# Ordering of the shared a0 split semaphore between VectorE and GpSimd in the four-layer conditional residual kernel

A Trainium2 kernel in raw Bass, reviewed for correctness before it was run.

## The reference

~~~python
import numpy as np
import jax
import jax.numpy as jnp
def _softmax(x, axis=-1):
    return jax.nn.softmax(x, axis=axis)
def _gelu(x):
    return jax.nn.gelu(x, approximate=True)
def _silu(x):
    return jax.nn.silu(x)
def _sigmoid(x):
    return jax.nn.sigmoid(x)
def _layernorm(x, axis=-1, eps=1e-05):
    m = jnp.mean(x, axis=axis, keepdims=True)
    v = jnp.var(x, axis=axis, keepdims=True)
    return (x - m) / jnp.sqrt(v + eps)
def _scatter_add(tgt, idx, src, axis=0):
    return tgt.at[idx].add(src)
def _segment_sum(src, seg, n):
    return jax.ops.segment_sum(src, seg, n)
kernel_name = 'mk_cond_resid_d4_seqx_r2_4bebe5'
def setup_inputs(seed: int=0):
    np.random.seed(seed)
    _w = jnp.asarray
    def _rec_inputs():
        import jax
        import jax.numpy as jnp
        _rk = jax.random.key(seed)
        x = -0.000125 + 0.9999 * jax.random.normal(jax.random.fold_in(_rk, 1), (32, 128, 2048), jnp.float32)
        _lenS = 128 - jax.random.randint(jax.random.fold_in(_rk, 7), (32,), 0, max(1, 128 // 4) + 1, jnp.int32)
        _lenS2 = 128 - jax.random.randint(jax.random.fold_in(_rk, 8), (32,), 0, max(1, 128 // 4) + 1, jnp.int32)
        cond_128 = 0.0061147 + 1.02565 * jax.random.normal(jax.random.fold_in(_rk, 11), (32, 128), jnp.float32)
        fside_S_0 = -0.022604 + 0.987366 * jax.random.normal(jax.random.fold_in(_rk, 12), (128,), jnp.float32)
        return (x, cond_128, fside_S_0)
    x, cond_128, fside_S_0 = _rec_inputs()
    def _L0_cond_setup():
        import jax, jax.numpy as jnp
        import numpy as np
        K = 8
        T = 1.0
        D_EMBD = 128
        IN_C = 128
        OUT_C = 128
        BS = 32
        H = 2048
        HID = 128
        key = jax.random.key(seed)
        ks = jax.random.split(key, 10)
        s = lambda fan_in: 1.0 / np.sqrt(fan_in)
        return {'x': jax.random.normal(ks[0], (BS, IN_C, H), dtype=jnp.float32), 'embedding': jax.random.normal(ks[1], (BS, D_EMBD), dtype=jnp.float32), 'W0': jax.random.normal(ks[2], (D_EMBD, HID), dtype=jnp.float32) * s(D_EMBD), 'b0': jnp.zeros((HID,), dtype=jnp.float32), 'W1': jax.random.normal(ks[3], (HID, HID), dtype=jnp.float32) * s(HID), 'b1': jnp.zeros((HID,), dtype=jnp.float32), 'W2': jax.random.normal(ks[4], (HID, K), dtype=jnp.float32) * s(HID), 'b2': jnp.zeros((K,), dtype=jnp.float32), 'weight': jax.random.normal(ks[5], (K, OUT_C, IN_C, 1), dtype=jnp.float32) * s(IN_C), 'bias_k': jax.random.normal(ks[6], (K, OUT_C), dtype=jnp.float32) * 0.1}
    _L0_cond_all = _L0_cond_setup()
    _L0_cond_in = {k: v for k, v in _L0_cond_all.items() if k in ('W0', 'b0', 'W1', 'b1', 'W2', 'b2', 'weight', 'bias_k')}
    del _L0_cond_all
    def _L1_cond_setup():
        import jax, jax.numpy as jnp
        import numpy as np
        from jax import lax
        N, C_IN, L = (32, 128, 2048)
        C_OUT, K, GROUPS = (128, 9, 4)
        C_DIM, PAD, STRIDE = (128, 4, 1)
        key = jax.random.key(seed)
        k1, k2, k3, k4, k5 = jax.random.split(key, 5)
        x = jax.random.normal(k1, (N, C_IN, L), dtype=jnp.float32)
        c = jax.random.normal(k2, (N, C_DIM), dtype=jnp.float32)
        weight = jax.random.normal(k3, (C_OUT, C_IN // GROUPS, K), dtype=jnp.float32)
        c_weight = jax.random.normal(k4, (C_OUT, C_DIM), dtype=jnp.float32)
        bias = jax.random.normal(k5, (C_OUT,), dtype=jnp.float32)
        return {'x': x, 'c': c, 'weight': weight, 'c_weight': c_weight, 'bias': bias}
    _L1_cond_all = _L1_cond_setup()
    _L1_cond_in = {k: v for k, v in _L1_cond_all.items() if k in ('weight', 'c_weight')}
    del _L1_cond_all
    def _L2_cond_setup():
        import jax, jax.numpy as jnp
        import numpy as np
        K = 8
        T = 1.0
        D_EMBD = 128
        IN_C = 128
        OUT_C = 128
        BS = 32
        H = 2048
        HID = 128
        key = jax.random.key(seed)
        ks = jax.random.split(key, 10)
        s = lambda fan_in: 1.0 / np.sqrt(fan_in)
        return {'x': jax.random.normal(ks[0], (BS, IN_C, H), dtype=jnp.float32), 'embedding': jax.random.normal(ks[1], (BS, D_EMBD), dtype=jnp.float32), 'W0': jax.random.normal(ks[2], (D_EMBD, HID), dtype=jnp.float32) * s(D_EMBD), 'b0': jnp.zeros((HID,), dtype=jnp.float32), 'W1': jax.random.normal(ks[3], (HID, HID), dtype=jnp.float32) * s(HID), 'b1': jnp.zeros((HID,), dtype=jnp.float32), 'W2': jax.random.normal(ks[4], (HID, K), dtype=jnp.float32) * s(HID), 'b2': jnp.zeros((K,), dtype=jnp.float32), 'weight': jax.random.normal(ks[5], (K, OUT_C, IN_C, 1), dtype=jnp.float32) * s(IN_C), 'bias_k': jax.random.normal(ks[6], (K, OUT_C), dtype=jnp.float32) * 0.1}
    _L2_cond_all = _L2_cond_setup()
    _L2_cond_in = {k: v for k, v in _L2_cond_all.items() if k in ('W0', 'b0', 'W1', 'b1', 'W2', 'b2', 'weight', 'bias_k')}
    del _L2_cond_all
    def _L3_cond_setup():
        import jax, jax.numpy as jnp
        import numpy as np
        K = 8
        T = 1.0
        D_EMBD = 128
        IN_C = 128
        OUT_C = 128
        BS = 32
        H = 2048
        HID = 128
        key = jax.random.key(seed)
        ks = jax.random.split(key, 10)
        s = lambda fan_in: 1.0 / np.sqrt(fan_in)
        return {'x': jax.random.normal(ks[0], (BS, IN_C, H), dtype=jnp.float32), 'embedding': jax.random.normal(ks[1], (BS, D_EMBD), dtype=jnp.float32), 'W0': jax.random.normal(ks[2], (D_EMBD, HID), dtype=jnp.float32) * s(D_EMBD), 'b0': jnp.zeros((HID,), dtype=jnp.float32), 'W1': jax.random.normal(ks[3], (HID, HID), dtype=jnp.float32) * s(HID), 'b1': jnp.zeros((HID,), dtype=jnp.float32), 'W2': jax.random.normal(ks[4], (HID, K), dtype=jnp.float32) * s(HID), 'b2': jnp.zeros((K,), dtype=jnp.float32), 'weight': jax.random.normal(ks[5], (K, OUT_C, IN_C, 1), dtype=jnp.float32) * s(IN_C), 'bias_k': jax.random.normal(ks[6], (K, OUT_C), dtype=jnp.float32) * 0.1}
    _L3_cond_all = _L3_cond_setup()
    _L3_cond_in = {k: v for k, v in _L3_cond_all.items() if k in ('W0', 'b0', 'W1', 'b1', 'W2', 'b2', 'weight', 'bias_k')}
    del _L3_cond_all
    return {'x': x, 'cond_128': cond_128, 'fside_S_0': fside_S_0, 'L0_cond_W0': _L0_cond_in['W0'], 'L0_cond_b0': _L0_cond_in['b0'], 'L0_cond_W1': _L0_cond_in['W1'], 'L0_cond_b1': _L0_cond_in['b1'], 'L0_cond_W2': _L0_cond_in['W2'], 'L0_cond_b2': _L0_cond_in['b2'], 'L0_cond_weight': _L0_cond_in['weight'], 'L0_cond_bias_k': _L0_cond_in['bias_k'], 'L1_cond_weight': _L1_cond_in['weight'], 'L1_cond_c_weight': _L1_cond_in['c_weight'], 'L2_cond_W0': _L2_cond_in['W0'], 'L2_cond_b0': _L2_cond_in['b0'], 'L2_cond_W1': _L2_cond_in['W1'], 'L2_cond_b1': _L2_cond_in['b1'], 'L2_cond_W2': _L2_cond_in['W2'], 'L2_cond_b2': _L2_cond_in['b2'], 'L2_cond_weight': _L2_cond_in['weight'], 'L2_cond_bias_k': _L2_cond_in['bias_k'], 'L3_cond_W0': _L3_cond_in['W0'], 'L3_cond_b0': _L3_cond_in['b0'], 'L3_cond_W1': _L3_cond_in['W1'], 'L3_cond_b1': _L3_cond_in['b1'], 'L3_cond_W2': _L3_cond_in['W2'], 'L3_cond_b2': _L3_cond_in['b2'], 'L3_cond_weight': _L3_cond_in['weight'], 'L3_cond_bias_k': _L3_cond_in['bias_k']}
def reference(x, cond_128, fside_S_0, L0_cond_W0, L0_cond_b0, L0_cond_W1, L0_cond_b1, L0_cond_W2, L0_cond_b2, L0_cond_weight, L0_cond_bias_k, L1_cond_weight, L1_cond_c_weight, L2_cond_W0, L2_cond_b0, L2_cond_W1, L2_cond_b1, L2_cond_W2, L2_cond_b2, L2_cond_weight, L2_cond_bias_k, L3_cond_W0, L3_cond_b0, L3_cond_W1, L3_cond_b1, L3_cond_W2, L3_cond_b2, L3_cond_weight, L3_cond_bias_k):
    import jax
    import jax.numpy as jnp
    def _L0_cond_ref(x, embedding, W0, b0, W1, b1, W2, b2, weight, bias_k):
        import jax, jax.numpy as jnp
        import numpy as np
        K = 8
        T = 1.0
        D_EMBD = 128
        IN_C = 128
        OUT_C = 128
        BS = 32
        H = 2048
        HID = 128
        h = jax.nn.gelu(embedding @ W0 + b0, approximate=False)
        h = jax.nn.gelu(h @ W1 + b1, approximate=False)
        att = jax.nn.softmax((h @ W2 + b2) / T, axis=-1)
        agg_w = jnp.einsum('bk,koi->boi', att, weight[..., 0])
        agg_b = att @ bias_k
        out = jnp.einsum('boi,bih->boh', agg_w, x) + agg_b[:, :, None]
        return out
    def _L1_cond_ref(x, c, weight, c_weight, bias):
        import jax, jax.numpy as jnp
        import numpy as np
        from jax import lax
        N, C_IN, L = (32, 128, 2048)
        C_OUT, K, GROUPS = (128, 9, 4)
        C_DIM, PAD, STRIDE = (128, 4, 1)
        out = lax.conv_general_dilated(x, weight, window_strides=(STRIDE,), padding=[(PAD, PAD)], dimension_numbers=('NCH', 'OIH', 'NCH'), feature_group_count=GROUPS)
        ctx = jnp.einsum('nd,od->no', c, c_weight)
        out = out + ctx[:, :, None] + bias[None, :, None]
        return out
    def _L2_cond_ref(x, embedding, W0, b0, W1, b1, W2, b2, weight, bias_k):
        import jax, jax.numpy as jnp
        import numpy as np
        K = 8
        T = 1.0
        D_EMBD = 128
        IN_C = 128
        OUT_C = 128
        BS = 32
        H = 2048
        HID = 128
        h = jax.nn.gelu(embedding @ W0 + b0, approximate=False)
        h = jax.nn.gelu(h @ W1 + b1, approximate=False)
        att = jax.nn.softmax((h @ W2 + b2) / T, axis=-1)
        agg_w = jnp.einsum('bk,koi->boi', att, weight[..., 0])
        agg_b = att @ bias_k
        out = jnp.einsum('boi,bih->boh', agg_w, x) + agg_b[:, :, None]
        return out
    def _L3_cond_ref(x, embedding, W0, b0, W1, b1, W2, b2, weight, bias_k):
        import jax, jax.numpy as jnp
        import numpy as np
        K = 8
        T = 1.0
        D_EMBD = 128
        IN_C = 128
        OUT_C = 128
        BS = 32
        H = 2048
        HID = 128
        h = jax.nn.gelu(embedding @ W0 + b0, approximate=False)
        h = jax.nn.gelu(h @ W1 + b1, approximate=False)
        att = jax.nn.softmax((h @ W2 + b2) / T, axis=-1)
        agg_w = jnp.einsum('bk,koi->boi', att, weight[..., 0])
        agg_b = att @ bias_k
        out = jnp.einsum('boi,bih->boh', agg_w, x) + agg_b[:, :, None]
        return out
    x = x + _L0_cond_ref(x, cond_128, L0_cond_W0, L0_cond_b0, L0_cond_W1, L0_cond_b1, L0_cond_W2, L0_cond_b2, L0_cond_weight, L0_cond_bias_k)
    x = x + _L1_cond_ref(x, cond_128, L1_cond_weight, L1_cond_c_weight, fside_S_0)
    x = x + _L2_cond_ref(x, cond_128, L2_cond_W0, L2_cond_b0, L2_cond_W1, L2_cond_b1, L2_cond_W2, L2_cond_b2, L2_cond_weight, L2_cond_bias_k)
    x = x + _L3_cond_ref(x, cond_128, L3_cond_W0, L3_cond_b0, L3_cond_W1, L3_cond_b1, L3_cond_W2, L3_cond_b2, L3_cond_weight, L3_cond_bias_k)
    return x
_drawn_inputs = setup_inputs
def setup_inputs(seed=0):
    import zlib
    import numpy as np
    out = dict(_drawn_inputs(seed))
    spreads = {'L0_cond_b0': (0.0, 0.728),
     'L0_cond_b1': (0.0, 0.447),
     'L0_cond_b2': (0.0, 0.416),
     'L2_cond_b0': (0.0, 0.747),
     'L2_cond_b1': (0.0, 0.385),
     'L2_cond_b2': (0.0, 0.44),
     'L3_cond_b0': (0.0, 0.613),
     'L3_cond_b1': (0.0, 0.398),
     'L3_cond_b2': (0.0, 0.311)}
    factors = {'L2_cond_bias_k': 36.771, 'L3_cond_bias_k': 40.863}
    for name, (base, spread) in spreads.items():
        noise = np.random.default_rng([zlib.crc32(name.encode()), seed]).standard_normal(out[name].shape)
        drawn = base * np.exp(spread * noise) if base else spread * noise
        out[name] = jnp.asarray(drawn.astype(out[name].dtype))
    for name, factor in factors.items():
        out[name] = (out[name] * factor).astype(out[name].dtype)
    return out
~~~

## The kernel before

This version failed with a semaphore race:

~~~text
SemaphoreRace: DVE (I-9548) waits for semaphore $155 a0_split >= 3, which can be met by DVE (I-9546) (incremented it to 3) and also by Pool (I-9187) (incremented it to 4): on hardware the wait may pass after either.
~~~

~~~python
from contextlib import ExitStack
import concourse.bass as bass
from concourse import mybir
F32 = mybir.dt.float32
F32R = mybir.dt.float32r
ALU = mybir.AluOpType
ACT = mybir.ActivationFunctionType
AX_X = mybir.AxisListType.X
P = 128
B = 32
L = 2048
K = 8
PH = 4
G = 4
CG = P // G
T = L // PH
TAPS = 9
SHIFTS = 3
TAPMATS = SHIFTS * PH
NL = 3
OG = 16
NOG = P // OG
MIXES = NL * NOG
NETS = (range(0, 1), range(1, NL))
MIXES_AHEAD = 3
DMA = 16
PAIR = 2
HALVES = 2
PER = PH // HALVES
REP_DMAS = G * PH
YBUFS = 4
N_COND, N_W0, N_B0, N_B1 = 0, B, B + NL * P, B + NL * P + NL
N_W1 = N_B1 + NL
N_W2 = N_W1 + NL * P
NET_COLS = N_W2 + NL * K
EARLY_MIXES = 11
PARTS = ((0, 0, range(11, 14)), (0, 1, range(14, 18)), (1, 0, range(18, MIXES)))
def rows(g):
    return slice(CG * g, CG * (g + 1))
def wait(eng, semaphore, value):
    if value > 0:
        eng.wait_ge(semaphore, value)
def cond_resid_kernel(nc, x, net, b2, consts, mix, bias, conv, c_weight, w3, out):
    with ExitStack() as ctx:
        def sb(name, shape, dt=F32):
            return ctx.enter_context(nc.sbuf_tensor(name, shape, dt))
        def sem(name):
            return ctx.enter_context(nc.semaphore(name))
        def two(name, shape, dt=F32):
            return [sb(f"{name}{j}", shape, dt) for j in range(2)]
        x_sb = two("x_sb", [P, PH, T])
        x_hi = two("x_hi", [P, PER, T], F32R)
        x_lo = two("x_lo", [P, PER, T], F32R)
        x1_hi = two("x1_hi", [P, PH, T + 2], F32R)
        x1_lo = two("x1_lo", [P, PH, T + 2], F32R)
        x2_hi = two("x2_hi", [P, G, T], F32R)
        x2_lo = two("x2_lo", [P, G, T], F32R)
        y_all = sb("y_all", [P, YBUFS, PER, T])
        a0_hi = two("a0_hi", [P, P], F32R)
        a0_lo = two("a0_lo", [P, P], F32R)
        m_hi = two("m_hi", [P, G, P], F32R)
        m_lo = two("m_lo", [P, G, P], F32R)
        m_rep = sb("m_rep", [P, 2, PAIR, G, P])
        a0_all = sb("a0_all", [P, B, P])
        m_all = sb("m_all", [P, B, P])
        conv_hi = sb("conv_hi", [P, TAPMATS, P], F32R)
        conv_lo = sb("conv_lo", [P, TAPMATS, P], F32R)
        c0_all = sb("c0_all", [P, B])
        d_all = sb("d_all", [P, B, G])
        e_all = sb("e_all", [P, B])
        consts_sb = sb("consts_sb", [P, P + OG + G + CG])
        eye_sb, mask_sb = consts_sb[:, 0:P], consts_sb[:, P:P + OG]
        fside_sb, eye32_sb = consts_sb[:, P + OG:P + OG + G], consts_sb[:, P + OG + G:]
        conv_f = sb("conv_f", [P, TAPMATS, P])
        cw_sb = sb("cw_sb", [P, G, P])
        a3_all = sb("a3_all", [P, B, P])
        b2_sb = sb("b2_sb", [1, NL * K])
        bias_sb = sb("bias_sb", [K, NL, P])
        att3_sb = sb("att3_sb", [P, B])
        ones_sb = sb("ones_sb", [1, B])
        hid0 = sb("hid0", [P, NL, B])
        hid1 = sb("hid1", [P, NL, B])
        lmax = sb("lmax", [B, NL])
        lsub = sb("lsub", [B, NL, K])
        lexp = sb("lexp", [B, NL, K])
        lsum = sb("lsum", [B, NL])
        linv = sb("linv", [B, NL])
        att = sb("att", [B, NL, K, OG])
        att_hi = sb("att_hi", [P, NL, B], F32R)
        att_lo = sb("att_lo", [P, NL, B])
        att_t = sb("att_t", [K, NL, B])
        c2_att = sb("c2_att", [P, NOG, B])
        def by_og(flat, at):
            return flat[:, at:at + NOG * P].rearrange("p (g m) -> p g m", g=NOG)
        m_flat = m_all[:].rearrange("p n m -> p (n m)")
        mix_f = [by_og(m_flat, NOG * P * n) for n in range(NL)]
        bias2_rows = by_og(m_flat, NOG * P * NL)[0:K]
        rep_flat = m_rep[:].rearrange("p s k g m -> p (s k g m)")
        net_sb = rep_flat[:, 0:NET_COLS]
        w3_sb = by_og(rep_flat, NOG * P)
        x2_flat = [[b[:].rearrange("p g t -> p (g t)") for b in pair] for pair in (x2_hi, x2_lo)]
        mix_parts = [[by_og(x2_flat[half][n // 2], NOG * P * (n % 2)) for half in range(2)] for n in range(NL)]
        def by_batch(flat, at):
            return flat[:, at:at + B * OG].rearrange("p (b o) -> p b o", b=B)
        spread = [[by_batch(b[:].rearrange("p j m -> p (j m)"), 0) for b in (conv_hi, conv_lo)]]
        spread += [[by_batch(x2_flat[half][1], NOG * P + B * OG * n) for half in range(2)] for n in range(NL - 1)]
        a23_all = [y_all[:].rearrange("p s q t -> p (s q t)").rearrange("p (n m) -> p n m", n=B), a3_all]
        cond_sb = net_sb[:, N_COND:N_COND + B]
        w0_sb = net_sb[:, N_W0:N_W0 + NL * P].rearrange("p (n m) -> p n m", n=NL)
        w1_sb = net_sb[:, N_W1:N_W1 + NL * P].rearrange("p (n m) -> p n m", n=NL)
        w2_sb = net_sb[:, N_W2:N_W2 + NL * K].rearrange("p (n k) -> p n k", n=NL)
        b0_sb, b1_sb = net_sb[:, N_B0:N_B0 + NL], net_sb[:, N_B1:N_B1 + NL]
        def banks(name, n):
            return ctx.enter_context(nc.psum_tensor(name, [P, n, T], F32))
        cv_ps = banks("cv_ps", G)
        l0_ps = banks("l0_ps", 2)
        y_ps = banks("y_ps", 2)
        net_loaded = sem("net_loaded")
        net2_loaded = sem("net2_loaded")
        consts_loaded = sem("consts_loaded")
        mix_loaded = [sem(f"mix_loaded{n}") for n in range(NL)]
        bias_loaded = sem("bias_loaded")
        conv_loaded = sem("conv_loaded")
        e_loaded = sem("e_loaded")
        x_loaded = [sem(f"x_loaded{j}") for j in range(2)]
        x_first = [sem(f"x_first{j}") for j in range(2)]
        rep_loaded = [sem(f"rep_loaded{j}") for j in range(2)]
        stored = [sem(f"stored{j}") for j in range(YBUFS)]
        ones_set = sem("ones_set")
        chain = sem("chain")
        pool_chain = sem("pool_chain")
        h_made = [sem(f"h{n}_made") for n in range(2)]
        gelus = [sem(f"gelus{n}") for n in range(2)]
        logits_made = sem("logits_made")
        logits_less_max = sem("logits_less_max")
        exp_done = sem("exp_done")
        att_ready = sem("att_ready")
        att_made = sem("att_made")
        att_split = sem("att_split")
        att3_ready = sem("att3_ready")
        att_t_made = sem("att_t_made")
        att_t_ready = sem("att_t_ready")
        spread_hi = [sem(f"spread_hi{n}") for n in range(NL)]
        spread_lo = [sem(f"spread_lo{n}") for n in range(NL)]
        mix_split = [sem(f"mix_split{n}") for n in range(NL)]
        mix_made = sem("mix_made")
        mix_out = sem("mix_out")
        c_made = sem("c_made")
        bias_out = sem("bias_out")
        c2_att_ready = sem("c2_att_ready")
        e_made = sem("e_made")
        e_out = sem("e_out")
        m_made = sem("m_made")
        m_out = sem("m_out")
        zero_cols = sem("zero_cols")
        conv_split = sem("conv_split")
        a0_split = sem("a0_split")
        m_split = sem("m_split")
        x_hi_done = sem("x_hi_done")
        x_lo_done = sem("x_lo_done")
        l0_done = sem("l0_done")
        x1_hi_done = sem("x1_hi_done")
        x1_lo_done = sem("x1_lo_done")
        conv_done = sem("conv_done")
        x2_hi_done = sem("x2_hi_done")
        x2_lo_done = sem("x2_lo_done")
        y_done = sem("y_done")
        y_out = sem("y_out")
        prep_ps = [cv_ps[:, 2, :], cv_ps[:, 3, :], cv_ps[:, 0, :], cv_ps[:, 1, :]]
        RING = len(prep_ps)
        h_ps = [[cv_ps[:, h, 0:B]] + [y_ps[:, h, B * n:B * (n + 1)] for n in range(NL - 1)] for h in range(2)]
        logits_ps = [cv_ps[0:B, 2, 0:K].rearrange("b (n k) -> b n k", k=K),
                     y_ps[0:B, 0, 128:128 + (NL - 1) * K].rearrange("b (n k) -> b n k", k=K)]
        d_ps = y_ps[:, 1, 96:96 + G * B].rearrange("p (g n) -> p g n", g=G)
        c2_ps = y_ps[:, 1, 256:256 + NOG * B].rearrange("p (g n) -> p g n", g=NOG)
        c0_ps, e_ps = y_ps[:, 0, 256:256 + B], y_ps[:, 0, 256 + B:256 + 2 * B]
        att_ps = [l0_ps[:, 0, 0:B], l0_ps[:, 1, 0:B], l0_ps[:, 1, B:2 * B]]
        block = ctx.enter_context(nc.Block())
        @block.sync
        def _(sp):
            def load_half(n, h):
                sp.dma_start(x_sb[n % 2][:, PER * h:PER * (h + 1)],
                             x[n, :, PER * h:PER * (h + 1), :]).then_inc(x_first[h], DMA)
            def load(n):
                wait(sp, x_lo_done, HALVES * (n - 1))
                sp.dma_start(x_sb[n % 2][:], x[n]).then_inc(x_loaded[n % 2], DMA)
            def replicate(pair, phases):
                if pair >= B // PAIR:
                    return
                sp.wait_ge(m_out, pair + 1)
                wait(sp, m_split, 2 * PAIR * (pair - 1))
                for p in phases:
                    for g in range(G):
                        sp.dma_start(m_rep[rows(p), pair % 2, :, g, :],
                                     m_all[rows(g), PAIR * pair:PAIR * (pair + 1), :]).then_inc(
                                         rep_loaded[pair % 2], DMA)
            def store(n, h):
                k = HALVES * n + h
                sp.wait_ge(y_out, PH * n + PER * (h + 1))
                sp.dma_start(out[n, :, PER * h:PER * (h + 1), :], y_all[:, k % YBUFS]).then_inc(stored[k % YBUFS], DMA)
            sp.dma_start(net_sb[:, :N_W1], net[:, :N_W1]).then_inc(net_loaded, DMA)
            sp.dma_start(net_sb[:, N_W1:], net[:, N_W1:]).then_inc(net2_loaded, DMA)
            sp.dma_start(b2_sb[:], b2).then_inc(net2_loaded, DMA)
            sp.dma_start(consts_sb[:], consts).then_inc(consts_loaded, DMA)
            sp.dma_start(mix_f[0], mix[:, 0]).then_inc(mix_loaded[0], DMA)
            sp.dma_start(cw_sb[:], c_weight).then_inc(bias_loaded, DMA)
            sp.dma_start(bias_sb[:], bias[:, :NL * P].rearrange("k (n m) -> k n m", n=NL)).then_inc(bias_loaded, DMA)
            load_half(0, 0)
            for n in range(1, NL):
                sp.dma_start(mix_f[n], mix[:, n]).then_inc(mix_loaded[n], DMA)
            load_half(0, 1)
            sp.dma_start(bias2_rows, bias[:, NL * P:].rearrange("k (g m) -> k g m", g=NOG)).then_inc(e_loaded, DMA)
            sp.dma_start(w3_sb, w3).then_inc(e_loaded, DMA)
            sp.dma_start(conv_f[:], conv).then_inc(conv_loaded, DMA)
            load(1)
            load(2)
            sp.wait_ge(e_made, 1)
            sp.wait_ge(bias_out, 2)
            replicate(0, range(PH))
            for n in range(B + 2):
                if n + 3 < B:
                    load(n + 3)
                pair, part = (n + 2) // 2, range(PER * (n % 2), PER * (n % 2 + 1))
                replicate(pair, part[:1])
                if 0 <= n - 2:
                    store(n - 2, 1)
                replicate(pair, part[1:])
                if 0 <= n - 1 < B:
                    store(n - 1, 0)
            for j in range(YBUFS):
                sp.wait_ge(stored[j], DMA * (HALVES * B // YBUFS))
        @block.tensor
        def _(pe):
            def hidden(layer, nets):
                pe.wait_ge(net2_loaded if layer else net_loaded, 2 * DMA if layer else DMA)
                for n in nets:
                    if layer:
                        pe.wait_ge(gelus[0], n + 1)
                    w, a = (w1_sb[:, n, :], hid0[:, n, :]) if layer else (w0_sb[:, n, :], cond_sb)
                    pe.matmul(h_ps[layer][n], w, a, start=True, stop=True).then_inc(h_made[layer], 1)
            def logits(part):
                nets = NETS[part]
                ps = logits_ps[part]
                pe.wait_ge(ones_set, 1)
                pe.matmul(ps.rearrange("b n k -> b (n k)"), ones_sb[:], b2_sb[:, K * nets.start:K * nets.stop],
                          start=True, stop=False, skip_group_check=True)
                for n in nets:
                    pe.wait_ge(gelus[1], n + 1)
                    mm = pe.matmul(ps[:, n - nets.start, :], hid1[:, n, :], w2_sb[:, n, :], start=False, stop=True,
                                   skip_group_check=True)
                mm.then_inc(logits_made, 1)
            def attention(part):
                pe.wait_ge(consts_loaded, DMA)
                pe.wait_ge(att_ready, part + 1)
                for n in NETS[part]:
                    mm = pe.matmul(att_ps[n], att[:, n].rearrange("b k o -> b (k o)"), eye_sb[0:B, 0:B], start=True,
                                   stop=True)
                mm.then_inc(att_made, 1)
            def bias_d(groups):
                pe.wait_ge(bias_loaded, 2 * DMA)
                for g in groups:
                    pe.matmul(d_ps[:, g, :], cw_sb[:, g, :], cond_sb, start=True, stop=True)
            def mixture(n):
                layer, o = n // NOG, n % NOG
                if o == 0:
                    pe.wait_ge(mix_split[layer], 2)
                    pe.wait_ge(spread_hi[layer], 1)
                wait(pe, mix_out, n + 1 - RING)
                (w_hi, w_lo), (a_hi, a_lo) = mix_parts[layer], spread[layer]
                for k, (w, a) in enumerate(((w_hi, a_hi), (w_lo, a_hi), (w_hi, a_lo))):
                    if o == 0 and k == 2:
                        pe.wait_ge(spread_lo[layer], 1)
                    mm = pe.matmul(prep_ps[n % RING], w[:, o, :], a.rearrange("p b o -> p (b o)"), start=(k == 0),
                                   stop=(k == 2))
                mm.then_inc(mix_made, 1)
            def pair_product(m):
                if m == 0:
                    pe.wait_ge(mix_out, MIXES)
                wait(pe, m_out, m + 1 - RING)
                for k in range(PAIR):
                    n = PAIR * m + k
                    mm = pe.matmul(prep_ps[m % RING][:, P * k:P * (k + 1)], a23_all[0][:, n, :], a23_all[1][:, n, :],
                                   start=True, stop=True)
                mm.then_inc(m_made, 1)
            def bias_e():
                pe.wait_ge(c2_att_ready, 1)
                pe.wait_ge(bias_out, 2)
                for n in range(1, NL):
                    pe.matmul(e_ps, bias_sb[:, n, :], att_t[:, n, :], start=(n == 1), stop=False)
                for g in range(NOG):
                    mm = pe.matmul(e_ps, w3_sb[:, g, :], c2_att[:, g, :], start=False, stop=(g == NOG - 1))
                mm.then_inc(e_made, 1)
            def layer0(n, h):
                if n == 0 and h == 0:
                    pe.wait_ge(att_split, 4)
                    pe.wait_ge(att3_ready, 1)
                    pe.wait_ge(att_t_ready, 1)
                pe.wait_ge(a0_split, 2 * (n + 1))
                pe.wait_ge(x_lo_done, HALVES * n + h + 1)
                for k in range(PER):
                    q = PER * h + k
                    wait(pe, x1_lo_done, PH * n + q - 1)
                    for i, (w, a) in enumerate(((a0_hi, x_hi), (a0_lo, x_hi), (a0_hi, x_lo))):
                        mm = pe.matmul(l0_ps[:, k, :], w[n % 2][:], a[h][:, k, :], start=(i == 0), stop=(i == 2))
                    mm.then_inc(l0_done, 1)
            def conv_steps(n, g):
                if n == 0 and g == 0:
                    pe.wait_ge(conv_split, 2)
                    pe.wait_ge(zero_cols, 4)
                    pe.wait_ge(m_out, B // PAIR)
                pe.wait_ge(x1_lo_done, PH * (n + 1))
                wait(pe, x2_lo_done, PH * (n - 1) + g + 1)
                i, steps = 0, 3 * TAPMATS
                for j in range(TAPMATS):
                    s, q = j // PH, j % PH
                    for w, a in ((conv_hi, x1_hi), (conv_lo, x1_hi), (conv_hi, x1_lo)):
                        mm = pe.matmul(cv_ps[:, g, :], w[rows(g), j, :], a[n % 2][rows(g), q, s:s + T],
                                       start=(i == 0), stop=(i == steps - 1))
                        i += 1
                        if i == steps:
                            mm.then_inc(conv_done, 1)
                        yield
            def out_bank(n, p):
                if n < B - 1:
                    return y_ps[:, p % 2, :]
                return (y_ps, cv_ps)[p // 2][:, p % 2, :]
            def out_steps(n, p):
                pe.wait_ge(m_split, 2 * (n + 1))
                pe.wait_ge(x2_lo_done, PH * (n + 1))
                wait(pe, y_out, PH * n + p - 1)
                i, steps = 0, 3 * G
                for g in range(G):
                    for w, a in ((m_hi, x2_hi), (m_lo, x2_hi), (m_hi, x2_lo)):
                        mm = pe.matmul(out_bank(n, p), w[n % 2][rows(p), g, :], a[n % 2][rows(p), g, :],
                                       start=(i == 0), stop=(i == steps - 1))
                        i += 1
                        if i == steps:
                            mm.then_inc(y_done, 1)
                        yield
            def lane(n, g):
                if g >= PER and 0 <= n - 2:
                    yield from out_steps(n - 2, g)
                if n < B:
                    yield from conv_steps(n, g)
                if g < PER and 0 <= n - 1 < B:
                    yield from out_steps(n - 1, g)
            def turn(n):
                quads = [lane(n, g) for g in range(G)]
                slot, busy = 0, True
                while busy:
                    busy = sum([next(q, True) is None for q in quads]) > 0
                    slot += 1
                    if slot == 3 * G and n + 1 < B:
                        layer0(n + 1, 1)
            hidden(0, NETS[0])
            hidden(0, NETS[1])
            hidden(1, NETS[0])
            logits(0)
            attention(0)
            bias_d(range(0, G // 2))
            hidden(1, NETS[1])
            mixture(0)
            logits(1)
            for n in range(1, MIXES_AHEAD):
                mixture(n)
            attention(1)
            for n in range(NL):
                mm = pe.matmul(l0_ps[0:K, 1, 128 + B * n:128 + B * (n + 1)], att[:, n, :, 0], eye_sb[0:B, 0:B],
                               start=True, stop=True)
            mm.then_inc(att_t_made, 1)
            for n in range(MIXES_AHEAD, NOG):
                mixture(n)
            bias_d(range(G // 2, G))
            pe.wait_ge(att_t_ready, 1)
            pe.matmul(c0_ps, bias_sb[:, 0, :], att_t[:, 0, :], start=True, stop=True)
            pe.wait_ge(e_loaded, 2 * DMA)
            for i, n in enumerate(range(NOG, EARLY_MIXES)):
                for g in range(NOG * i // (EARLY_MIXES - NOG), NOG * (i + 1) // (EARLY_MIXES - NOG)):
                    mm = pe.matmul(c2_ps[:, g, :], bias2_rows[:, g, :], att_t[:, 1, :], start=True, stop=True)
                if n == EARLY_MIXES - 1:
                    mm.then_inc(c_made, 1)
                mixture(n)
            for i, (n, h, mixes) in enumerate(PARTS):
                layer0(n, h)
                if i == 1:
                    bias_e()
                for m in mixes:
                    mixture(m)
            for m in range(B // PAIR):
                pair_product(m)
            for n in range(B + 2):
                turn(n)
                if n + 2 < B:
                    layer0(n + 2, 0)
        @block.scalar
        def _(act):
            for part, nets in enumerate(NETS):
                for layer, (bias, to) in enumerate(((b0_sb, hid0), (b1_sb, hid1))):
                    act.wait_ge(h_made[layer], nets.stop)
                    for n in nets:
                        nc.scalar.activation(to[:, n, :], h_ps[layer][n], ACT.Gelu,
                                             bias=bias[:, n:n + 1]).then_inc(gelus[layer], 1)
                act.wait_ge(logits_less_max, part + 1)
                nc.scalar.activation(lexp[:, nets.start:nets.stop], lsub[:, nets.start:nets.stop],
                                     ACT.Exp).then_inc(exp_done, 1)
            def split_x_hi(h):
                act.wait_ge(x_first[h], DMA)
                nc.scalar.activation(x_hi[h][:], x_sb[0][:, PER * h:PER * (h + 1)], ACT.Identity).then_inc(x_hi_done, 1)
            def split_mix_hi(n):
                act.wait_ge(mix_loaded[n], DMA)
                nc.scalar.activation(mix_parts[n][0], mix_f[n], ACT.Identity).then_inc(mix_split[n], 1)
            def x1_out(n, h):
                for k in range(PER):
                    q = PER * h + k
                    act.wait_ge(l0_done, PH * n + q + 1)
                    nc.scalar.activation(x1_hi[n % 2][:, q, 1:T + 1], l0_ps[:, k, :], ACT.Identity,
                                         bias=c0_all[:, n:n + 1]).then_inc(x1_hi_done, 1)
            def x2_out(n, groups):
                for g in groups:
                    act.wait_ge(conv_done, PH * n + g + 1)
                    nc.scalar.activation(x2_hi[n % 2][:, g, :], cv_ps[:, g, :], ACT.Identity,
                                         bias=d_all[:, n, g:g + 1]).then_inc(x2_hi_done, 1)
            def evacuate_y(n, h):
                k = HALVES * n + h
                wait(act, stored[k % YBUFS], DMA * (k // YBUFS))
                for p in range(PER * h, PER * (h + 1)):
                    act.wait_ge(y_done, PH * n + p + 1)
                    bank = y_ps if n < B - 1 or h == 0 else cv_ps
                    nc.scalar.activation(y_all[:, k % YBUFS, p % PER, :], bank[:, p % PER, :], ACT.Identity,
                                         bias=e_all[:, n:n + 1]).then_inc(y_out, 1)
            split_mix_hi(1)
            split_x_hi(0)
            split_mix_hi(2)
            split_x_hi(1)
            act.wait_ge(bias_out, 2)
            for n, h, _ in PARTS:
                x1_out(n, h)
            for m in range(B // PAIR):
                act.wait_ge(m_made, m + 1)
                nc.scalar.activation(m_all[:, PAIR * m:PAIR * (m + 1), :].rearrange("p n m -> p (n m)"),
                                     prep_ps[m % RING][:, 0:PAIR * P], ACT.Identity).then_inc(m_out, 1)
            act.wait_ge(e_out, 1)
            for n in range(B + 2):
                if 0 <= n - 2:
                    evacuate_y(n - 2, 1)
                if n + 1 < B:
                    x1_out(n + 1, 1)
                if n < B:
                    x2_out(n, range(0, PER))
                if 0 <= n - 1 < B:
                    evacuate_y(n - 1, 0)
                if n < B:
                    x2_out(n, range(PER, G))
                if n + 2 < B:
                    x1_out(n + 2, 0)
        @block.gpsimd
        def _(pool):
            nc.gpsimd.memset(ones_sb[:], 1.0).then_inc(ones_set, 1)
            for j in range(2):
                for buf in (x1_hi[j], x1_lo[j]):
                    nc.gpsimd.memset(buf[:, :, 0:T + 2:T + 1].bitcast(F32), 0.0).then_inc(zero_cols, 1)
            def spread_part(layer, half):
                src = (att_hi[:].bitcast(F32), att_lo[:])[half][:, layer, :]
                nc.gpsimd.tensor_tensor(spread[layer][half], src.unsqueeze(2).to_broadcast([P, B, OG]),
                                        mask_sb.unsqueeze(1).to_broadcast([P, B, OG]),
                                        ALU.mult).then_inc((spread_hi, spread_lo)[half][layer], 1)
            def split_mix_lo(n):
                pool.wait_ge(mix_loaded[n], DMA)
                pool.wait_ge(mix_split[n], 1)
                nc.gpsimd.tensor_tensor(mix_parts[n][1], mix_f[n], mix_parts[n][0].bitcast(F32),
                                        ALU.subtract).then_inc(mix_split[n], 1)
            def split_a0(n):
                wait(pool, l0_done, PH * (n - 1))
                nc.gpsimd.tensor_copy(a0_hi[n % 2][:], a0_all[:, n, :]).then_inc(a0_split, 1)
                pool.wait_ge(a0_split, 2 * n + 1)
                nc.gpsimd.tensor_tensor(a0_lo[n % 2][:], a0_all[:, n, :], a0_hi[n % 2][:].bitcast(F32),
                                        ALU.subtract).then_inc(a0_split, 1)
            def split_m(n):
                pair = n // PAIR
                src = m_rep[:, pair % 2, n % PAIR]
                pool.wait_ge(rep_loaded[pair % 2], DMA * REP_DMAS * (pair // 2 + 1))
                wait(pool, y_done, PH * (n - 1))
                nc.gpsimd.tensor_copy(m_hi[n % 2][:], src).then_inc(m_split, 1)
                pool.wait_ge(m_split, 2 * n + 1)
                nc.gpsimd.tensor_tensor(m_lo[n % 2][:], src, m_hi[n % 2][:].bitcast(F32),
                                        ALU.subtract).then_inc(m_split, 1)
            split_mix_lo(0)
            pool.wait_ge(consts_loaded, DMA)
            pool.wait_ge(att_split, 2)
            spread_part(0, 1)
            split_mix_lo(1)
            pool.wait_ge(att_split, 4)
            spread_part(1, 0)
            spread_part(1, 1)
            split_mix_lo(2)
            spread_part(2, 0)
            spread_part(2, 1)
            pool.wait_ge(conv_loaded, DMA)
            for q in range(PH):
                centre = conv_f[:, PH + q, rows(q)]
                nc.gpsimd.tensor_tensor(centre, centre, eye32_sb, ALU.add).then_inc(pool_chain, 1)
            pool.wait_ge(pool_chain, PH)
            pool.wait_ge(mix_made, NOG)
            nc.gpsimd.tensor_copy(conv_hi[:], conv_f[:]).then_inc(conv_split, 1)
            pool.wait_ge(conv_split, 1)
            nc.gpsimd.tensor_tensor(conv_lo[:], conv_f[:], conv_hi[:].bitcast(F32), ALU.subtract).then_inc(conv_split, 1)
            split_a0(2)
            for n in range(B):
                split_m(n)
                if n + 3 < B:
                    split_a0(n + 3)
        @block.vector
        def _(dve):
            steps = [0]
            def after(ins):
                steps[0] += 1
                ins.then_inc(chain, 1)
                dve.wait_ge(chain, steps[0])
            def mix_evacuate(n):
                layer, o = n // NOG, n % NOG
                to = a0_all if layer == 0 else a23_all[layer - 1]
                dve.wait_ge(mix_made, n + 1)
                nc.vector.tensor_tensor(to[:, :, OG * o:OG * (o + 1)],
                                        prep_ps[n % RING].rearrange("p (b o) -> p b o", b=B),
                                        eye_sb[:, OG * o:OG * (o + 1)].unsqueeze(1).to_broadcast([P, B, OG]),
                                        ALU.add).then_inc(mix_out, 1)
            def split_x_lo(n, h):
                dve.wait_ge(x_hi_done, HALVES * n + h + 1)
                nc.vector.tensor_tensor(x_lo[h][:], x_sb[n % 2][:, PER * h:PER * (h + 1)], x_hi[h][:].bitcast(F32),
                                        ALU.subtract).then_inc(x_lo_done, 1)
            def split_x(n, h):
                dve.wait_ge(x_loaded[n % 2], DMA * ((n + 1) // 2 if n % 2 else n // 2))
                wait(dve, l0_done, PH * (n - 1) + PER * (h + 1))
                nc.vector.tensor_copy(x_hi[h][:], x_sb[n % 2][:, PER * h:PER * (h + 1)]).then_inc(x_hi_done, 1)
                split_x_lo(n, h)
            def split_a0(n):
                nc.vector.tensor_scalar(a0_hi[n % 2][:], a0_all[:, n, :], 1.0, None, ALU.mult).then_inc(a0_split, 1)
                dve.wait_ge(a0_split, 2 * n + 1)
                nc.vector.tensor_tensor(a0_lo[n % 2][:], a0_all[:, n, :], a0_hi[n % 2][:].bitcast(F32),
                                        ALU.subtract).then_inc(a0_split, 1)
            def x1_out(n, h):
                for k in range(PER):
                    q = PER * h + k
                    dve.wait_ge(x1_hi_done, PH * n + q + 1)
                    nc.vector.scalar_tensor_tensor(x1_lo[n % 2][:, q, 1:T + 1], l0_ps[:, k, :], c0_all[:, n:n + 1],
                                                   x1_hi[n % 2][:, q, 1:T + 1].bitcast(F32), ALU.add,
                                                   ALU.subtract).then_inc(x1_lo_done, 1)
            def x2_out(n, groups):
                for g in groups:
                    dve.wait_ge(x2_hi_done, PH * n + g + 1)
                    nc.vector.scalar_tensor_tensor(x2_lo[n % 2][:, g, :], cv_ps[:, g, :], d_all[:, n, g:g + 1],
                                                   x2_hi[n % 2][:, g, :].bitcast(F32), ALU.add,
                                                   ALU.subtract).then_inc(x2_lo_done, 1)
            def less_maximum(part):
                nets = slice(NETS[part].start, NETS[part].stop)
                dve.wait_ge(logits_made, part + 1)
                after(nc.vector.tensor_reduce(lmax[:, nets], logits_ps[part], AX_X, ALU.max))
                nc.vector.tensor_tensor(lsub[:, nets], logits_ps[part],
                                        lmax[:, nets].unsqueeze(2).to_broadcast([B, len(NETS[part]), K]),
                                        ALU.subtract).then_inc(logits_less_max, 1)
            def normalise(part):
                nets = slice(NETS[part].start, NETS[part].stop)
                shape = [B, len(NETS[part]), K, OG]
                dve.wait_ge(exp_done, part + 1)
                after(nc.vector.tensor_reduce(lsum[:, nets], lexp[:, nets], AX_X, ALU.add))
                after(nc.vector.reciprocal(linv[:, nets], lsum[:, nets]))
                nc.vector.tensor_tensor(att[:, nets], lexp[:, nets].unsqueeze(3).to_broadcast(shape),
                                        linv[:, nets].unsqueeze(2).unsqueeze(3).to_broadcast(shape),
                                        ALU.mult).then_inc(att_ready, 1)
            def split_att(part, src, nets):
                dve.wait_ge(att_made, part + 1)
                nc.vector.tensor_copy(att_hi[:, nets], src).then_inc(att_split, 1)
                dve.wait_ge(att_split, 2 * part + 1)
                nc.vector.tensor_tensor(att_lo[:, nets], src, att_hi[:, nets].bitcast(F32),
                                        ALU.subtract).then_inc(att_split, 1)
            less_maximum(0)
            dve.wait_ge(mix_loaded[0], DMA)
            nc.vector.tensor_copy(mix_parts[0][0], mix_f[0]).then_inc(mix_split[0], 1)
            normalise(0)
            split_att(0, att_ps[0], 0)
            dve.wait_ge(consts_loaded, DMA)
            nc.vector.tensor_tensor(spread[0][0], att_hi[:, 0, :].bitcast(F32).unsqueeze(2).to_broadcast([P, B, OG]),
                                    mask_sb.unsqueeze(1).to_broadcast([P, B, OG]), ALU.mult).then_inc(spread_hi[0], 1)
            mix_evacuate(0)
            less_maximum(1)
            normalise(1)
            for n in range(1, MIXES_AHEAD):
                mix_evacuate(n)
            dve.wait_ge(att_t_made, 1)
            split_att(1, l0_ps[:, 1, 0:2 * B].rearrange("p (n b) -> p n b", b=B), slice(1, NL))
            nc.vector.tensor_copy(att3_sb[:], att_ps[2]).then_inc(att3_ready, 1)
            nc.vector.tensor_copy(att_t[:], l0_ps[0:K, 1, 128:128 + NL * B].rearrange("k (n b) -> k n b",
                                                                                      n=NL)).then_inc(att_t_ready, 1)
            for n in range(MIXES_AHEAD, NOG):
                mix_evacuate(n)
                if n == NOG // 2:
                    split_x_lo(0, 0)
            dve.wait_ge(mix_out, NOG)
            split_a0(0)
            dve.wait_ge(c_made, 1)
            nc.vector.tensor_copy(c0_all[:], c0_ps).then_inc(bias_out, 1)
            nc.vector.tensor_tensor(d_all[:].rearrange("p n g -> p g n"), d_ps,
                                    fside_sb.unsqueeze(2).to_broadcast([P, G, B]), ALU.add).then_inc(bias_out, 1)
            dve.wait_ge(att3_ready, 1)
            nc.vector.tensor_tensor(c2_att[:], c2_ps, att3_sb[:].unsqueeze(1).to_broadcast([P, NOG, B]),
                                    ALU.mult).then_inc(c2_att_ready, 1)
            for n in range(NOG, EARLY_MIXES):
                mix_evacuate(n)
            split_x_lo(0, 1)
            dve.wait_ge(bias_out, 2)
            x1_out(0, 0)
            split_x(1, 0)
            split_a0(1)
            for n in PARTS[0][2]:
                mix_evacuate(n)
            x1_out(0, 1)
            split_x(1, 1)
            for n in PARTS[1][2]:
                mix_evacuate(n)
            dve.wait_ge(e_made, 1)
            nc.vector.tensor_copy(e_all[:], e_ps).then_inc(e_out, 1)
            x1_out(1, 0)
            for n in PARTS[2][2]:
                mix_evacuate(n)
            for n in range(B):
                if n + 1 < B:
                    x1_out(n + 1, 1)
                if n + 2 < B:
                    split_x(n + 2, 0)
                    split_x(n + 2, 1)
                x2_out(n, range(0, PER))
                x2_out(n, range(PER, G))
                if n + 2 < B:
                    x1_out(n + 2, 0)
_INS = ["x", "net", "b2", "consts", "mix", "bias", "conv", "c_weight", "w3"]
def kernel(**inputs):
    import numpy as np
    import concourse.bacc as bacc
    from concourse.bass_utils import run_bass_kernel_spmd
    a = {n: np.asarray(v) for n, v in inputs.items()}
    layers = ("L0", "L2", "L3")
    def stack(name, axis):
        return np.stack([a[f"{n}_cond_{name}"] for n in layers], axis=axis)
    taps = a["L1_cond_weight"].reshape(G, CG, CG, TAPS)
    conv = np.zeros((G, CG, SHIFTS, PH, PH, CG), np.float32)
    for s in range(SHIFTS):
        for q in range(PH):
            for p in range(PH):
                k = PH * (s - 1) + q - p + TAPS // 2
                if 0 <= k < TAPS:
                    conv[:, :, s, q, p, :] = taps[:, :, :, k].transpose(0, 2, 1)
    def by_phase(m):
        m = m.reshape(m.shape[0], G, 1, CG)
        return np.broadcast_to(m, (m.shape[0], G, PH, CG)).reshape(m.shape[0], G, P)
    def by_columns(m):
        return m.reshape(K, NOG, OG, P).transpose(0, 2, 1, 3).reshape(K * OG, NOG, P)
    w = [a[f"{n}_cond_weight"][..., 0] for n in layers]
    laid = {
        "x": a["x"].reshape(B, P, T, PH).transpose(0, 1, 3, 2),
        "net": np.concatenate([a["cond_128"].T, stack("W0", 1).reshape(P, NL * P), stack("b0", 1), stack("b1", 1),
                               stack("W1", 1).reshape(P, NL * P), stack("W2", 1).reshape(P, NL * K)], axis=1),
        "b2": stack("b2", 0).reshape(1, NL * K),
        "consts": np.concatenate([np.eye(P, dtype=np.float32), np.tile(np.eye(OG, dtype=np.float32), (K, 1)),
                                  by_phase(a["fside_S_0"].reshape(1, P))[0].T,
                                  np.tile(np.eye(CG, dtype=np.float32), (G, 1))], axis=1),
        "mix": np.stack([by_columns(w[0]), by_columns(w[1].transpose(0, 2, 1)), by_columns(w[2])], axis=1),
        "bias": np.concatenate([stack("bias_k", 1).reshape(K, NL * P), np.broadcast_to(
            a["L2_cond_bias_k"].reshape(K, NOG, 1, OG), (K, NOG, K, OG)).reshape(K, NOG * P)], axis=1),
        "w3": by_columns(w[2].transpose(0, 2, 1)),
        "conv": conv.reshape(P, TAPMATS, P),
        "c_weight": by_phase(a["L1_cond_c_weight"].T),
    }
    nc = bacc.Bacc("TRN2", target_bir_lowering=False, num_devices=1)
    arrays, args = {}, []
    for name in _INS:
        v = np.ascontiguousarray(laid[name])
        arrays[f"in_{name}_dram"] = v
        args.append(nc.dram_tensor(f"in_{name}_dram", v.shape, mybir.dt.from_np(v.dtype), kind="ExternalInput").ap())
    args.append(nc.dram_tensor("out_dram", (B, P, PH, T), F32, kind="ExternalOutput").ap())
    cond_resid_kernel(nc, *args)
    got = run_bass_kernel_spmd(nc, [arrays], core_ids=[0]).results[0]["out_dram"]
    return np.ascontiguousarray(got.transpose(0, 1, 3, 2)).reshape(B, P, L)
~~~

## The change

Batches 0 and 1 have their layer-0 matrices split into hi and lo parts on VectorE, and GpSimd takes over from batch 2; both engines count on `a0_split`. The change makes GpSimd wait until VectorE's four increments have landed before it adds its own, so that each value of the semaphore has exactly one producer. The rest of the kernel keeps its pipeline: layer 0, a phase-packed grouped conv, and a fused product of the last two layers, interleaved on TensorE over row tiles.

~~~diff
--- before.py
+++ after.py
@@ -503,8 +503,9 @@
             pool.wait_ge(mix_made, NOG)
             nc.gpsimd.tensor_copy(conv_hi[:], conv_f[:]).then_inc(conv_split, 1)
             pool.wait_ge(conv_split, 1)
             nc.gpsimd.tensor_tensor(conv_lo[:], conv_f[:], conv_hi[:].bitcast(F32), ALU.subtract).then_inc(conv_split, 1)
+            pool.wait_ge(a0_split, 4)
             split_a0(2)
             for n in range(B):
                 split_m(n)
                 if n + 3 < B:
~~~

## The check

The check is the build for the chip, then a run in the instruction-level simulator with its race detector on. The run must end, and the outputs must be finite and agree with the reference within bounds. The ways it can end:

A. it passes
B. a data race: two accesses to the same memory (SBUF, PSUM or DRAM) that nothing orders, a PSUM bank conflict among them
C. a semaphore race: a wait that different increments can meet, or an increment or clear that is not ordered with a wait and can change what the wait sees
D. deadlock or hang: instructions wait on each other for ever, whether the build finds the cycle, the simulator stops, or the run times out
E. NaN or inf turns up in an output or on the way
F. wrong values: finite, but they differ from the reference by more than the check allows
G. a read of memory that was never written or still holds another tile's data, or an access out of bounds
H. the build refuses the kernel: no space, an operand or instruction that the hardware rules do not allow, or a check of the builder such as low-precision accumulation
I. the chip stops the program with an error

## The review, before the run

**The changed semaphore.** VectorE takes `a0_split` to 1, 2 in `split_a0(0)` and 3, 4 in `split_a0(1)`. GpSimd now passes `pool.wait_ge(a0_split, 4)` before adding 5 and 6, so VectorE's wait for 3 has one source. TensorE's `2 * (n + 1)` waits are also unambiguous. The reported race is closed.

**Does the new wait block anything?** VectorE reaches `split_a0(1)` through `x1_out(0, 0)` and `split_x(1, 0)`. These need `l0_done` 2, ScalarE's `x1_hi` and `load(1)`. All GpSimd work they depend on (spreads, `split_mix_lo`) precedes the wait. No cycle here.

**Other shared semaphores.**
- `x_hi_done`: ScalarE gives 1 and 2; VectorE waits for 2 before adding 3. Safe.
- `mix_split[n]`: GpSimd waits for 1 before adding 2. Safe.
- `rep_loaded`: refills are gated by `m_split >= 4*(pair-1)`. Safe.
- `x_loaded`, `stored`: each refill follows consumption. Safe.

**Buffers.**
- `a0_hi[0]` is rewritten after `l0_done >= 4`.
- `conv_hi`/`conv_lo` hold `spread[0]` until `mix_made >= NOG`.
- `m_rep` replaces `net_sb`/`w3_sb` after `e_made`.
- `x2_*` replaces the mix parts only after `conv_done`.
- `y_all` replaces `a23_all[0]` only after the pair products, by TensorE order.

**PSUM banks.** The prologue sharing of `y_ps` and `l0_ps` is covered by `gelus`, `att_ready`, `att_split`, `att_t_ready`, `c2_att_ready` and `bias_out`. The prep ring is covered by `mix_out` and `m_out`. No conflict found.

**Numerics and layout.** Tap index `PH*(s-1)+q-p+4`, the identity on the centre tap, the A3·A2 product and `e = b2 + W3 b2 + b3` all agree with the reference. The three-term hi/lo products look adequate.

**Output lanes, trip by trip.** For 2 <= n < 32, lanes 2 and 3 spend their first 12 steps on `out_steps(n-2, g)`. Lanes 0 and 1 first run 36 conv steps, then `out_steps(n-1, g)`. The second half of batch n-2 is therefore issued well before the first half of n-1. The guard `wait(pe, y_out, PH * n + p - 1)` can be met, since it asks for the evacuation of the bank's previous user.

**Turn 32 is different.** `n < B` is false, so lanes 0 and 1 have no conv in front. `quads` is stepped from g = 0, so the first TensorE instructions of the turn come from `out_steps(31, 0)`:
- They include a wait for `y_out >= 4*31 + 0 - 1 = 123`. The 123rd evacuation is batch 30, phase 2, the previous user of `y_ps` bank 0.
- That product is `out_steps(30, 2)`, in lane 2 of the same turn, issued after lane 0's wait.
- `y_done` increments issued before turn 32: lanes 0/1 in turns 1..31 give 62, lanes 2/3 in turns 2..31 give 60, total 122.
- ScalarE is in `evacuate_y(30, 1)` at `act.wait_ge(y_done, PH * n + p + 1)`, which is 123. `y_out` stands at 122.

TensorE waits for `y_out` 123, ScalarE for `y_done` 123, and only TensorE's later instructions can supply it. Per the Trainium skill's "TensorE: Matmul & The Clock Gate", matmuls stay in program order and only weight loads are pulled ahead, so nothing rescues the stream. SP also stops, at `store(30, 1)`, which needs `y_out` 124.

The `cv_ps` alternative in `out_bank` does not help. It covers only phases 2 and 3 of batch 31, while phases 0 and 1 still use `y_ps` and carry the same guard.

The earlier semaphore race concerns the prologue and could be reported before the run reached this tail, so that report does not clear it. The least trusted place is `lane`/`turn` at n = B. Issuing lanes 2 and 3 to completion before lanes 0 and 1 in that turn would break the cycle.

A 5%, B 3%, C 4%, D 84%, E 1%, F 1%, G 1%, H 0.5%, I 0.5%.
Forecast: D.

## The result

The version deadlocked.

~~~text
DeadlockException: Deadlock detected!
simulate(): machine quiescent with 9 timeline(s) still parked — deadlock:
  core 0 I-10401: parked on SemWait { wait: SyncWait { sync_type: semaphore, id: 97, ant_name: Some("barrier_Pool_Activation_PE_DVE_SP_release"), wait_mode: sem_ge_imm, wait_value: Some(1), wait_reg: None }, receive_overhead_ns: 11 }
  core 0 I-10405: parked on SemWait { wait: SyncWait { sync_type: semaphore, id: 96, ant_name: Some("barrier_Pool_Activation_PE_DVE_SP_gather"), wait_mode: sem_ge_imm, wait_value: Some(4), wait_reg: None }, receive_overhead_ns: 8 }
  core 0 I-625: parked on SemWait { wait: SyncWait { sync_type: semaphore, id: 166, ant_name: Some("y_out"), wait_mode: sem_ge_imm, wait_value: Some(124), wait_reg: None }, receive_overhead_ns: 0 }
  core 0 I-8179: parked on DeviceAcquire { device: Engine { engine: PE, component: WAIT_STAGE }, role: OTHER, parts: DeviceParts { mask: 65535, mode: 0 } }
  core 0 I-8179: parked on SemWait { wait: SyncWait { sync_type: semaphore, id: 166, ant_name: Some("y_out"), wait_mode: sem_ge_imm, wait_value: Some(123), wait_reg: None }, receive_overhead_ns: 29 }
  core 0 I-8182: parked on DeviceAcquire { device: Engine { engine: PE, component: WAIT_STAGE }, role: OTHER, parts: DeviceParts { mask: 65535, mode: 0 } }
  core 0 I-9139: parked on SemWait { wait: SyncWait { sync_type: semaphore, id: 165, ant_name: Some("y_done"), wait_mode: sem_ge_imm, wait_value: Some(123), wait_reg: None }, receive_overhead_ns: 8 }
  core 0 I-9141: parked on DeviceAcquire { device: Engine { engine: Activation, component: WAIT_STAGE }, role: OTHER, parts: DeviceParts { mask: 65535, mode: 0 } }
  core 0 I-9143: parked on DeviceAcquire { device: Engine { engine: Activation, component: WAIT_STAGE }, role: OTHER, parts: DeviceParts { mask: 65535, mode: 0 } }
  Core 0: ACT waits for PE, PE waits for ACT.
  Core 0: ACT is stuck at I-9139 (Activation, kernel.py:429): y_done (Sem165) is 122 and must be >= 123. PE I-8232 (Matmult, kernel.py:334) would add 1, but comes 47 instructions after I-8179, where PE is stuck; 5 more instructions would add to it.
  Core 0: PE is stuck at I-8179 (Matmult, kernel.py:334): y_out (Sem166) is 122 and must be >= 123. ACT I-9139 (Activation, kernel.py:429) would add 1, but ACT is stuck at it; 5 more instructions would add to it.
  Core 0: SP is stuck at I-625 (DMACopy, kernel.py:200): y_out (Sem166) is 122 and must be >= 124. ACT I-9139 (Activation, kernel.py:429) would add 1, but ACT is stuck at it; 5 more instructions would add to it.
[cut]
~~~

## The repair

A later version passed the same check. Against the failing version:

~~~diff
--- before.py
+++ after.py
@@ -321,13 +321,12 @@
                             mm.then_inc(conv_done, 1)
                         yield
             def out_bank(n, p):
-                if n < B - 1:
-                    return y_ps[:, p % 2, :]
-                return (y_ps, cv_ps)[p // 2][:, p % 2, :]
+                return (l0_ps if n == B - 1 and p >= PER else y_ps)[:, p % PER, :]
             def out_steps(n, p):
                 pe.wait_ge(m_split, 2 * (n + 1))
                 pe.wait_ge(x2_lo_done, PH * (n + 1))
-                wait(pe, y_out, PH * n + p - 1)
+                if n < B - 1 or p < PER:
+                    wait(pe, y_out, PH * n + p - 1)
                 i, steps = 0, 3 * G
                 for g in range(G):
                     for w, a in ((m_hi, x2_hi), (m_lo, x2_hi), (m_hi, x2_lo)):
@@ -338,12 +337,12 @@
                             mm.then_inc(y_done, 1)
                         yield
             def lane(n, g):
-                if g >= PER and 0 <= n - 2:
+                if g >= PER and 0 <= n - 2 < B - 1:
                     yield from out_steps(n - 2, g)
                 if n < B:
                     yield from conv_steps(n, g)
-                if g < PER and 0 <= n - 1 < B:
-                    yield from out_steps(n - 1, g)
+                if g < PER and 0 <= n - 1 < B - 1 or n == B + 1:
+                    yield from out_steps(min(n, B) - 1, g)
             def turn(n):
                 quads = [lane(n, g) for g in range(G)]
                 slot, busy = 0, True
@@ -425,7 +424,7 @@
                 wait(act, stored[k % YBUFS], DMA * (k // YBUFS))
                 for p in range(PER * h, PER * (h + 1)):
                     act.wait_ge(y_done, PH * n + p + 1)
-                    bank = y_ps if n < B - 1 or h == 0 else cv_ps
+                    bank = l0_ps if n == B - 1 and h else y_ps
                     nc.scalar.activation(y_all[:, k % YBUFS, p % PER, :], bank[:, p % PER, :], ACT.Identity,
                                          bias=e_all[:, n:n + 1]).then_inc(y_out, 1)
             split_mix_hi(1)
~~~

## Which parts matter

Each of these was run through the same check:

- the repair without its part at lines 324 to 326 (from `if n < B - 1:`) of the failing version: gave wrong values ("output 0 (32, 128, 2048): relative error 1.299e-01 (under 2e-2 is asked for); farthest at (31, 26, 882): -5.381042957305908 for 151.3580322265625")
- the repair without its part at lines 341 to 341 (from `if g >= PER and 0 <= n - 2:`) of the failing version: failed with a data race ("PsumBankConflict: PSUM bank conflict (core 0): Activation READ(l0_ps) and the earlier PE WRITE(l0_ps) both use PSUM bank 4, partitions 0-31, and nothing orders them: the earlier instruction is PE instruction #6687 and engine Activation is only synchronized with PE instructions through #6671. Two engines may not access one 2048-byte PSUM bank within the same 32-partition quadrant at the same time, reads included and whether or not their bytes overlap (here partitions 0-127 on PE and 0-127 on Activation): the bank is one single-ported RAM per partition and")
- the repair without its part at lines 428 to 428 (from `bank = y_ps if n < B - 1 or h == 0 else cv_ps`) of the failing version: gave wrong values ("output 0 (32, 128, 2048): relative error 1.532e-01 (under 2e-2 is asked for); farthest at (31, 26, 882): -13.351929664611816 for 151.3580322265625")
- only the part of the repair at lines 324 to 326 (from `if n < B - 1:`) of the failing version: deadlocked, as before
- only the part of the repair at lines 330 to 330 (from `wait(pe, y_out, PH * n + p - 1)`) of the failing version: deadlocked, as before
- only the part of the repair at lines 341 to 341 (from `if g >= PER and 0 <= n - 2:`) of the failing version: deadlocked, as before

## Why

**The fault.** In `lane`, the last output products get their place in the TensorE stream from the convolution in front of them:

`if g >= PER and 0 <= n - 2:` → `out_steps(n - 2, g)`
`if n < B:` → `conv_steps(n, g)`
`if g < PER and 0 <= n - 1 < B:` → `out_steps(n - 1, g)`

For n = 2 to 31, lanes 0 and 1 issue 36 conv steps first. Lanes 2 and 3 therefore finish the second half of batch n-2 long before lanes 0 and 1 start the first half of batch n-1. At n = 32 there is no convolution. `turn` steps the lanes in the order g = 0..3, so `out_steps(31, 0)` opens the turn.

Its guard `wait(pe, y_out, PH * n + p - 1)` asks for 4*31 + 0 - 1 = 123. Only (31, 0) gives that value, so I-8179 is its first matmul.

The `y_done` increments issued before turn 32 are 31*2 from lanes 0 and 1 (turns 1..31) and 30*2 from lanes 2 and 3 (turns 2..31). That makes 122, as the tool prints.

**The cycle.** In PE code order the waiter, I-8179, comes first. Every instruction that could still raise `y_done` comes after it; the tool names I-8232, 47 instructions later. ScalarE sits in `evacuate_y(30, 1)`, waiting for `y_done` 123 with `y_out` at 122. PE therefore waits for ACT at I-9139, and ACT waits for a PE instruction behind I-8179. SP waits for 124 in `store(30, 1)`.

**A second disorder in the same turn.** In the last sweep lane 0 completes before lane 2. I-8232 fits lane 0's own twelfth matmul: 44 matmuls plus the nine waits of lanes 1 to 3 make the id distance of 53. The 123rd `y_done` increment would then come from (31, 0), while ScalarE takes 123 to mean (30, 2). Deleting the guard alone would therefore not have been a cure (not run).

**What removes it.** The new last condition of `lane`, with `or n == B + 1` and `min(n, B) - 1`, keeps batch 31 out of turn 32. That turn now holds only (30, 2) and (30, 3), whose guards ask for 121 and 122 and can be met. Turn 33 runs all four phases of batch 31 together.

That in turn needs `if n < B - 1 or p < PER:`. Otherwise lane 2 would wait in the first sweep for `y_out` 125, which needs lane 0's last matmul (not run). Phases 2 and 3 may skip the guard because their banks, now in `l0_ps`, hold no earlier output product, and the last layer-0 results there were read before `conv_steps(31, g)` passed its wait for `x1_lo_done` 128. `y_done` increments then follow phase order again. This cures the fault rather than silencing the check.

**What the runs of parts say.**
- Line 341 alone still deadlocks, since turn 32 is unchanged by it. Without it, turn 33 runs (31, 2) and (31, 3) twice, and the second pass collides with ScalarE's reads of `l0_ps`. It is needed beside the new last condition.
- Line 330 alone still deadlocks, because phases 0 and 1 keep their guard.
- Lines 324–326 and line 428 are the two ends of one bank choice. Removing either makes ScalarE read a bank to which PE did not write that product, hence wrong values. They have no part in ending the deadlock. Keeping `cv_ps` on both sides looks possible, but is not run.

No run shows the repair without line 330, without lines 345–346, or with 345–346 alone.

The new `pool.wait_ge(a0_split, 4)` has no part in the cycle. The tail code is the same in the version before, which the checker stopped for the semaphore race.

## On a chip

It would very likely hang on a chip too. Each wait can be met only by work at or behind the other, and the Trainium skill's "TensorE: Matmul & The Clock Gate" says matmuls start and complete in program order, with only weight loads pulled ahead. No chip run is shown.

## The review in hindsight

The review was right, in both letter and mechanism. The deciding step was to trace turn 32 separately instead of extending the steady-state pattern: "`n < B` is false, so lanes 0 and 1 have no conv in front." The count of 62 + 60 = 122 against a wait for 123 then settled it, and the tool printed the same 122, 123 and 124. It also did not take the closed semaphore race as proof that the rest of the kernel had run.

One thing is missing. The review names `out_steps(30, 2)` as the product that must be evacuated, but does not say that in the interleaved order the next `y_done` increment would be lane 0's own. The counter's meaning was broken as well as the issue order. Its proposed cure, running lanes 2 and 3 to completion before lanes 0 and 1 in that turn, would set both right, but is not run.

## What to carry to other kernels

When interleaved generators share one in-order engine, trace the drain turns apart from the steady state. A guard that is safe only because other work happens to be issued first stops being safe when that work ends. Count the increments issued before each wait in the last turns, and check that completions still come in the order the consumer's counter assumes. When a repair moves a tile to another bank, change the producer and the consumer together: here the repair with either end left out gave wrong values.
